# A change to a kernel

A Trainium2 kernel in raw Bass. Each change is traced through the code before it is run; then its result is given, and at the end why.

## The inputs

From the reference program:

~~~python
kernel_name = 'mk_metaformer_d2_conv_nhwc768_r4_fcccb0'
~~~

The reference program's inputs, by name, type and shape:

~~~text
x: float32 [8, 16, 16, 192]
L0_conv_qkv_w: float32 [576, 192]
L0_conv_qkv_b: float32 [576]
L0_conv_proj_w: float32 [192, 192]
L0_conv_proj_b: float32 [192]
L0_conv_rel_pos_h: float32 [27, 16]
L0_conv_rel_pos_w: float32 [27, 16]
L0_ffn_Wg: float32 [192, 8]
L0_ffn_bg: float32 [8]
L0_ffn_W1: float32 [8, 192, 768]
L0_ffn_b1: float32 [8, 768]
L0_ffn_W2: float32 [8, 768, 192]
L0_ffn_b2: float32 [8, 192]
L1_conv_qkv_w: float32 [144, 48]
L1_conv_proj_w: float32 [192, 192]
L1_conv_proj_b: float32 [192]
L1_ffn_gate_w: float32 [8, 192]
L1_ffn_w1: float32 [8, 192, 768]
L1_ffn_b1: float32 [8, 768]
L1_ffn_w2: float32 [8, 768, 192]
L1_ffn_b2: float32 [8, 192]
~~~

## The kernel

This version passes the check below. Parts that the changes do not touch are left out, as marked.

~~~python
from contextlib import ExitStack
import concourse.bass as bass
from concourse import mybir
F32 = mybir.dt.float32
F32R = mybir.dt.float32r
BF16 = mybir.dt.bfloat16
F16 = mybir.dt.float16
I32 = mybir.dt.int32
ALU = mybir.AluOpType
ACT = mybir.ActivationFunctionType
AX = mybir.AxisListType
P = 128
IMGS, SIDE, C = 8, 16, 192
PIX = SIDE * SIDE
T = IMGS * PIX
TILES = T // P
KC = 96
# ... lines 18 to 21 left out
WS, NH, HD = 14, 12, 16
WA = WS * WS
WAH = WA // 2
NBD = SIDE * (SIDE - WS)
NBC = (SIDE - WS) * WS
# ... lines 27 to 42 left out
DIL = (1, 2, 3)
GRP, GCH = 4, C // 4
SPU = 8
E, F, FT = 8, 768, 768 // P
SLOTS = 42
# ... lines 48 to 51 left out
def build(nc, a, out):
    ctx = ExitStack()
    with ctx:
# ... lines 55 to 64 left out
        qkvd = dram("qkvd", [HD, 3 * len(DIL) * SPU, GRP, PIX])
        y1d = dram("y1d", [GRP * len(DIL) * SPU, PIX, HD])
        x_sb = sb("x_sb", [P, TILES, C])
# ... lines 68 to 87 left out
        qq = sb("qq", [P, 6144], F32R)
        kk = sb("kk", [P, 6144], F32R)
        pk = sb("pk", [P, NH, PADS], F32R)
        nm = sb("nm", [HC, 2, BT], F32R)
        gw = sb("gw", [P, 2, TILES])
        gidx = sb("gidx", [P, SLOTS], I32)
        sidx = sb("sidx", [P, SLOTS], I32)
        gcur = sb("gcur", [P, 3], I32)
        scur = sb("scur", [P, 3], I32)
        te = sb("te", [1, SLOTS], I32)
        rt = sb("rt", [P, 2816])
        totb = sb("totb", [P, 2, P], BF16)
        hotb = sb("hotb", [P, 2 * TILES * E], BF16)
        hotb_v = hotb[:, :].rearrange("p (c e) -> p c e", e=E)
        ROUTE_STEPS = [0]
        ps = ctx.enter_context(nc.psum_tensor("ps", [P, 8, 512], F32))
# ... lines 104 to 110 stand in the diff
        trib, iotb, onesb, iotsb = (CST[n].bitcast(BF16) for n in ("tri", "iot", "ones", "slots"))
        maskb = CST["mask"].bitcast(BF16).rearrange("p (h n) -> p h n", h=2)
        def ar(word, shape, parts=P):
            n = 1
            for s in shape:
                n *= s
            v = arena[0:parts, word:word + n]
            names = "abcd"[:len(shape)]
            if len(shape) > 1:
                v = v.rearrange(f"p ({' '.join(names)}) -> p {' '.join(names)}",
                                **{k: s for k, s in zip(names, shape)})
            return v
# ... lines 123 to 132 left out
        src_hi = ar(0, [3, BT]).bitcast(F32R)
        src_lo = ar(3 * BT, [3, BT]).bitcast(F32R)
        rel_hi = ar(6 * BT, [3, BT]).bitcast(F32R)
        rel_lo = ar(9 * BT, [3, BT]).bitcast(F32R)
        src_w = ar(12 * BT, [3, BT])
        rel_w = ar(15 * BT, [3, BT])
        pa = [ar(9216 + 1144 * i, [2, 2 * WA]) for i in range(EXPS)]
        pb = [ar(9216 + 1144 * i + 784, [3, NB]) for i in range(EXPS)]
        v0 = [ar(16080 + 1020 * i, [5, NH, VW]) for i in range(2)]
        relt = [ar(18120 + 1568 * i, [WS, H0 * WS]) for i in range(2)]
        ck, cq, cpt = ar(9216, [BT]), ar(9728, [BT]), ar(10240, [PADS])
        kq, kx = ar(10480, [NH]), ar(10492, [NH])
# ... lines 145 to 154 left out
        w1a = ar(0, [E, F])
        w1b = ar(E * F, [E, F // 2])
        w2s = ar(E * W1C, [E, FT, C])
        xn2 = w2s[:, E - 2:E].rearrange("p e f c -> p (e f c)")[:, 0:2 * TPB * C]\
            .rearrange("p (u t c) -> p u t c", u=2, t=TPB)
        raw = [ar(E * W1C + (E - 1) * W2C + W2C - (2 - u) * P, [P]) for u in range(2)]
# ... lines 161 to 163 left out
        hidT = [ar(E * F * 3 // 2 + F * r, [FT, P]) for r in range(3)]
# ... lines 165 to 168 left out
        yt = ar(0, [TILES, 2, C])
        q0 = qq[:, :].rearrange("p (c h n) -> p c h n", c=CPB, h=HC)
        k0 = kk[:, :].rearrange("p (c h n) -> p c h n", c=CPB, h=HC)
        S = {}
        def s_(name):
            if name not in S:
                S[name] = sem(name)
            return S[name]
        def blocks_of(v):
            return v.rearrange("p (b i y x) -> p b i y x", b=BLKS, i=2, y=SIDE)
# ... lines 179 to 187 left out
        def ln_moments(v, n, bs):
# ... lines 189 to 201 left out
            nc.vector.tensor_scalar(veps[:, bs[0]:bs[-1] + 1], mv[:, bs[0]:bs[-1] + 1, :, 1], LN_EPS[n], None, ALU.add)\
                .then_inc(s_("ln_eps"), 1)
        def ln_power(pool, n, bs):
            pool.wait_ge(s_("ln_eps"), turn_of(n, bs))
            nc.gpsimd.tensor_tensor(rstd[:, bs[0]:bs[-1] + 1], veps[:, bs[0]:bs[-1] + 1],
                                    CST["power"].unsqueeze(2).broadcast_to([P, len(bs), TPB]), ALU.pow)\
                .then_inc(s_("ln_root"), 1)
        def ln_refine(v, n, bs):
# ... lines 210 to 212 left out
            nc.vector.scalar_tensor_tensor(w, r, -0.5, r, ALU.mult, ALU.mult).then_inc(s_("ln_step"), 1)
            v.wait_ge(s_("ln_step"), turn * 2 - 1)
            nc.vector.tensor_tensor(w, w, e, ALU.mult).then_inc(s_("ln_step"), 1)
            v.wait_ge(s_("ln_step"), turn * 2)
            nc.vector.scalar_tensor_tensor(r, w, 1.5, r, ALU.add, ALU.mult).then_inc(s_("ln_rstd"), 1)
            v.wait_ge(s_("ln_rstd"), turn)
        def normalise_tile(to, b, j):
            return nc.vector.tensor_scalar(to, x_sb[:, b * TPB + j, :], mv[:, b, j, 0:1], rstd[:, b, j:j + 1],
                                           ALU.subtract, ALU.mult)
# ... lines 222 to 227 left out
        def block_scales(v, n, b):
            ln_refine(v, n, range(b, b + 1))
            nc.vector.scalar_tensor_tensor(offset[:, b], mv[:, b, :, 0], -1.0, rstd[:, b], ALU.mult, ALU.mult)\
# ... lines 231 to 239 left out
        def ln_transpose(pe, b):
# ... lines 241 to 243 left out
            for k in range(2):
                for j in range(TPB):
                    last = nc.tensor.transpose(ps[0:KC, b % 2 * 2 + k, j * P:(j + 1) * P],
                                               xn[:, b % 2, j, k * KC:(k + 1) * KC], ident)
# ... lines 248 to 257 left out
        def nx_transpose(pe, l, b):
# ... lines 259 to 268 left out
            for k in range(2):
                for j in range(TPB):
                    last = nc.tensor.transpose(ps[0:KC, nx_bank(l, b) + k, j * P:(j + 1) * P],
                                               x_sb[:, b * TPB + j, k * KC:(k + 1) * KC], ident)
            last.then_inc(s_("nx_transposed"), 1)
        def nx_copy(act, l, b):
# ... lines 275 to 277 left out
            elif l == 0:
                act.wait_ge(s_("misc_full"), FULL["v1", BLKS - 1])
            u = nx_bank(l, b)
            nc.scalar.activation(xnTb[b % 2][:, :, :], ps[0:KC, u:u + 2, :], ACT.Copy).then_inc(s_("nx_copied"), 1)
        def raw_logits(pe, l, b):
            pe.wait_ge(s_("nx_copied"), l * BLKS + b + 1)
            for k in range(2):
                for j in range(TPB):
                    last = nc.tensor.matmul(ps[32 * j:32 * j + E, nx_bank(l, b), 0:P], wg[l][:, k, :],
                                            xnTb[b % 2][:, k, j * P:(j + 1) * P], start=k == 0, stop=k == 1,
                                            skip_group_check=True)
# ... lines 289 to 295 left out
        def router_logits(pe, l, b):
            pe.wait_ge(s_("raw_copied"), l * BLKS + b + 1)
            nc.tensor.transpose(ps[:, LOGITS, b * P:b * P + RAW_ROWS], raw[b % 2][0:RAW_ROWS],
                                ident[0:RAW_ROWS, 0:RAW_ROWS]).then_inc(s_("logits_mm"), 1)
        def window_pieces(s):
            rest = s[:, 2 * WA:BT].rearrange("p (i n) -> p i n", i=2)
            return (s[:, 0:2 * WA].rearrange("p (i y x) -> p i y x", i=2, x=WS),
                    rest[:, :, 0:NBD].rearrange("p i (y x) -> p i y x", x=SIDE - WS),
                    rest[:, :, NBD:NB1].rearrange("p i (y x) -> p i y x", x=WS))
        def natural_pieces(s):
            v = s.rearrange("p (i y x) -> p i y x", i=2, y=SIDE)
            return v[:, :, 0:WS, 0:WS], v[:, :, :, WS:SIDE], v[:, :, WS:SIDE, 0:WS]
# ... lines 308 to 314 left out
        FRONT = ("x0", "x1", "t0", "t2", "r0", "r1", "t1", "r2", "v0", "v1")
        EARLY = ("x0", "x1", "t0", "t2", "r0", "r1", "t1")
        def misc_uses():
            for n, kind in enumerate(FRONT):
                yield kind, 0, n, n
            for n, kind in enumerate(EARLY):
                yield kind, 1, 10 + 2 * n, 10 + 2 * n + (kind == "r0")
            yield "m", 0, 18.5, 18.5
            for b in range(BLKS):
# ... lines 324 to 327 left out
                if b + 1 < BLKS:
                    yield "r2", b + 1, at(0, 2), at(2, 0)
                    yield "v0", b + 1, at(6, 0), at(6, 0)
                    yield "v1", b + 1, at(9, 0), at(9, 0)
                if b + 2 < BLKS:
                    yield "x0", b + 2, at(3, 0), at(3, 0)
# ... lines 334 to 369 left out
        def stores(kind):
            lo, hi = slice(0, H0), slice(H0, NH)
            q_hi, q_lo = slice(0, HD), slice(QLO, QLO + HD)
            k_hi, k_lo = slice(0, HD), slice(HD, 2 * HD)
            rh, rw = slice(QREL, QREL + WS), slice(QREL + WS, QREL + 2 * WS)
            lh, lw = slice(QRELLO, QRELLO + WS), slice(QRELLO + WS, QRELLO + 2 * WS)
# ... lines 376 to 388 left out
        def store(eng, kind, b):
            for to, rows, heads, src, m, p0, p1 in stores(kind):
                eng.dma_start(to[b, rows, heads].rearrange("r h n -> h r n"), src[p0:p1, m].bitcast(F32))\
# ... lines 392 to 396 left out
        def attn0_sync(sp):
            def load(b, cc):
# ... lines 399 to 406 left out
                hs = slice(cc * HC, (cc + 1) * HC)
# ... lines 408 to 492 left out
        def attn0_vector(v):
# ... lines 494 to 507 left out
            def centre_router_weights(bank):
                for l in range(2):
                    sums = ps[0:KC, bank, 5 * KC + l * E:5 * KC + (l + 1) * E].unsqueeze(1).broadcast_to([KC, 2, E])
                    nc.vector.scalar_tensor_tensor(wg[l][:], sums, -1.0 / C, wg[l][:], ALU.mult, ALU.add)\
                        .then_inc(s_("wg_centred"), 1)
            def values(b, g):
# ... lines 514 to 521 left out
                nc.vector.tensor_tensor(v0[b % 2][0:NB, 4, hs, 0:HD],
                                        ps[0:NB, bank, 4 * KC:5 * KC].rearrange("p (h c) -> p h c", c=HD),
                                        bias[0:NB], ALU.add).then_inc(s_("dve_emptied"), 1)
# ... lines 525 to 591 left out
        def attn0_tensor(pe):
            mm = nc.tensor.matmul
# ... lines 594 to 684 left out
            def values_product(n, part):
                b, g = n // (NH // HP), n % (NH // HP)
                pe.wait_ge(s_("os_ready"), n)
                pe.wait_ge(s_(EMPTIED["v1", b][0]), EMPTIED["v1", b][1])
# ... lines 689 to 766 left out
            pe.wait_ge(s_(EMPTIED["v1", 0][0]), EMPTIED["v1", 0][1])
# ... lines 768 to 994 left out
        COLS = 2 * TILES
# ... lines 996 to 1014 left out
        def moe_sync(sp, l):
            if l == 0:
                sp.wait_ge(s_("pv_done"), GROUPS)
            else:
                sp.wait_ge(s_("y1_out"), 16 * 4 * len(DIL))
# ... lines 1020 to 1038 left out
        def moe_vector(v, l):
# ... lines 1040 to 1052 left out
            logits, masked, shifted, place, ex = (tmp(TILES, E) for _ in range(5))
# ... lines 1054 to 1058 left out
            pos, row, tile_, place_, slab = (tmp(COLS) for _ in range(5))
# ... lines 1060 to 1071 left out
            rev = CST["rev"].unsqueeze(1).broadcast_to([P, TILES, E])
# ... lines 1073 to 1076 left out
            step(vec.tensor_tensor(logits, ps[:, LOGITS, :].rearrange("p (t n) -> p t n", t=TILES)[:, :, 0:E],
                                   per_token(rstd[:, :, :].rearrange("p b j -> p (b j)")), ALU.mult))
            step(vec.tensor_tensor(logits, logits, bg[l][:].unsqueeze(1).broadcast_to([P, TILES, E]), ALU.add))
            for k, (src, value) in enumerate(((logits, top), (masked, second))):
                step(vec.tensor_reduce(value, src, AX.X, ALU.max))
                step(vec.tensor_tensor(place, src, per_token(value), ALU.is_equal))
                step(vec.tensor_tensor(place, place, rev, ALU.mult))
                step(vec.tensor_reduce(best, place, AX.X, ALU.max))
                step(vec.tensor_tensor(hot[:, k], place, per_token(best), ALU.is_equal))
                if k == 0:
                    vec.tensor_tensor(shifted, logits, per_token(top), ALU.subtract).then_inc(s_("shifted"), 1)
                    step(vec.scalar_tensor_tensor(masked, hot[:, 0], -1e30, logits, ALU.mult, ALU.add))
# ... lines 1089 to 1092 left out
            step(vec.tensor_scalar(counts.bitcast(I32), ps[:, RANKS, COLS * E:COLS * E + E], float(P - 1), None, ALU.add))
            step(vec.tensor_scalar(counts.bitcast(I32), counts.bitcast(I32), 7, None, ALU.logical_shift_right))
            step(vec.tensor_copy(tiles, counts.bitcast(I32)))
            step(vec.tensor_tensor(below, CST["lt"].rearrange("p (a b) -> p a b", a=E),
                                   tiles.unsqueeze(1).broadcast_to([P, E, E]), ALU.mult))
            step(vec.tensor_reduce(first_tile, below, AX.X, ALU.add))
            vec.tensor_tensor(end, first_tile, tiles, ALU.add)
            step(vec.tensor_scalar(base, first_tile, float(P), None, ALU.mult))
            step(vec.tensor_tensor(slot, ps[:, RANKS, 0:COLS * E].rearrange("p (c e) -> p c e", e=E), per_column(base),
                                   ALU.add))
            step(vec.tensor_tensor(slot, slot, hot_flat, ALU.mult))
            step(vec.tensor_reduce(pos, slot, AX.X, ALU.add))
            step(vec.tensor_copy(row.bitcast(I32), pos))
            vec.tensor_scalar(tile_.bitcast(I32), row.bitcast(I32), 7, None, ALU.logical_shift_right)
            step(vec.tensor_scalar(pos.bitcast(I32), row.bitcast(I32), P - 1, None, ALU.bitwise_and))
            place16 = place_.bitcast(F16)[:, 0:COLS].rearrange("p (q c) -> p q c", c=PIECE)
            slab16 = slab.bitcast(F16)[:, 0:COLS].rearrange("p (q c) -> p q c", c=PIECE)
            vec.tensor_copy(place16.rearrange("p q c -> p (q c)"), pos.bitcast(I32))
# ... lines 1111 to 1115 left out
            vec.tensor_tensor(ids, slots16.unsqueeze(1).broadcast_to([P, PIECES1, SLOTS, PIECE]),
                              slab16.unsqueeze(2).broadcast_to([P, PIECES1, SLOTS, PIECE]), ALU.is_equal)\
# ... lines 1118 to 1120 left out
            vec.tensor_tensor(ids, ids, tok16.unsqueeze(2).broadcast_to([P, PIECES1, SLOTS, PIECE]), ALU.mult)\
# ... lines 1122 to 1124 left out
            step(vec.tensor_tensor(over, CST["iots"][0:1].unsqueeze(2).broadcast_to([1, SLOTS, E - 1]),
                                   end[0:1, 0:E - 1].unsqueeze(1).broadcast_to([1, SLOTS, E - 1]), ALU.is_ge))
            v.wait_ge(s_("tables_mm"), l + 1)
            step(vec.tensor_copy(low, ps[:, TABLES, SLOTS:2 * SLOTS]))
            step(vec.tensor_tensor(table, ps[:, TABLES, 0:SLOTS], low, ALU.add))
            vec.tensor_scalar(gidx[:], table, -1.0, 0.0, ALU.add, ALU.max).then_inc(s_("routed"), 1)
            step(vec.tensor_reduce(owner, over, AX.X, ALU.add))
            vec.tensor_copy(te[:], owner).then_inc(s_("te_ready"), 1)
            step(vec.tensor_scalar(low, low, 0.0, None, ALU.is_gt))
            vec.tensor_scalar(empty, table, 0.0, 4.0 * T, ALU.is_equal, ALU.mult)
            step(vec.scalar_tensor_tensor(twice, table, 2.0, low, ALU.mult, ALU.add))
            step(vec.scalar_tensor_tensor(sidx[:], twice, -2.0, empty, ALU.add, ALU.add))
            v.wait_ge(s_("exp_gates"), l + 1)
            step(vec.tensor_reduce(total, ex, AX.X, ALU.add))
            step(vec.reciprocal(gw[:, 0], total))
            step(vec.tensor_tensor(place, ex, hot[:, 1], ALU.mult))
            step(vec.tensor_reduce(share, place, AX.X, ALU.add))
            step(vec.tensor_tensor(gw[:, 1], share, gw[:, 0], ALU.mult))
            if l == 1:
                step(vec.tensor_tensor(total, gw[:, 0], gw[:, 1], ALU.add))
                step(vec.tensor_scalar(total, total, 1e-9, None, ALU.add))
                step(vec.reciprocal(total, total))
                step(vec.tensor_tensor(gw[:], gw[:], total.unsqueeze(1).broadcast_to([P, 2, TILES]), ALU.mult))
# ... lines 1148 to 1152 left out
            def result(n, trip, r):
# ... lines 1154 to 1156 left out
                vec.tensor_tensor(ys[r], product(r), b2s[:, e, :], ALU.add).then_inc(s_("y_ready"), 1)
# ... lines 1158 to 1188 left out
            for b in range(BLKS):
                v.wait_ge(s_(f"y_in{b}"), 16 * (l + 1))
                for k in range(2):
                    if k:
                        v.wait_ge(s_("first_added"), l * BLKS + b + 1)
                    for t in range(b * TPB, (b + 1) * TPB):
                        last = vec.scalar_tensor_tensor(x_sb[:, t], yt[:, t, k], gw[:, k, t:t + 1], x_sb[:, t],
                                                        ALU.mult, ALU.add)
# ... lines 1197 to 1204 left out
        def moe_tensor(pe, l):
            n0 = l * MT
            mm = nc.tensor.matmul
# ... lines 1208 to 1211 left out
            for _ in range(4):
                mm(ps[:, 2, :], ident, cst[:, 0:BT], start=True, stop=True)
            pe.wait_ge(s_("hot_ready"), l + 1)
            flat = hotb_v.rearrange("p c e -> p (c e)")
            for h in range(2):
                last = mm(ps[:, TOTALS, h:h + 1], flat[:, h * P:(h + 1) * P], onesb[:, 0:1], start=True, stop=True)
            last.then_inc(s_("totals_mm"), 1)
            mm(ps[:, RANKS, 0:COLS * E], trib, flat, start=True, stop=False, skip_group_check=True)
            pe.wait_ge(s_("totals_out"), l + 1)
            for h in range(2):
                last = mm(ps[:, RANKS, 0:COLS * E + E], totb[:, h], maskb[:, h], start=False, stop=h == 1,
                          skip_group_check=True)
            last.then_inc(s_("ranks_mm"), 1)
            for _ in range(6):
                mm(ps[:, 0, :], ident, cst[:, 0:BT], start=True, stop=True)
            for c in range(COLS):
                if c % PIECE == 0:
                    pe.wait_ge(s_("hots_ready"), (l * COLS + c) // PIECE + 1)
                k = c // TILES
                last = mm(ps[:, TABLES, k * SLOTS:(k + 1) * SLOTS], rowhot[:, c // PIECE, :, c % PIECE],
                          ids[:, c // PIECE, :, c % PIECE],
                          start=c % TILES == 0, stop=c % TILES == TILES - 1)
            last.then_inc(s_("tables_mm"), 1)
            for _ in range(4):
                mm(ps[:, 0, :], ident, cst[:, 0:BT], start=True, stop=True)
            def gathered(n, trip, r):
                pe.wait_ge(s_(f"gathered{r}"), (trip + 1 + l * TRIPS) * 16)
                nc.tensor.transpose(arrived(r)[:, 0], xg[r][:, 0:KA], ident)
                nc.tensor.transpose(arrived(r)[:, 1], xg[r][:, KA:2 * P], ident)\
                    .then_inc(s_("trx_done"), 1)
            def upper(n, r, first):
# ... lines 1243 to 1246 left out
                for f in range(FT):
                    last = mm(hidden(r, f), wcura[r][:, f * P:(f + 1) * P], xgT[r][:, 0, :], start=f < 2, stop=False,
                              skip_group_check=True)
                last.then_inc(s_("upper_done"), 1)
            def lower(n, r):
                pe.wait_ge(s_("wcurb_ready"), n + 1)
                for f in range(FT):
                    rows = slice(f % 2 * KB, (f % 2 + 1) * KB)
                    last = mm(hidden(r, f), wcurb[r][rows, f // 2 * P:(f // 2 + 1) * P], xgT[r][rows, 1, :], start=False,
                              stop=f >= FT - 2, skip_group_check=True)
                last.then_inc(s_("up_done"), 1)
            def down(n, r):
                e = pe.value_load(te[0:1, bass.ds(n - n0, 1)], min_val=0, max_val=E - 1)
                pe.wait_ge(s_("hid_ready"), n + 1)
                for f in range(FT):
                    last = mm(product(r), hidT[r][:, f, :], w2s[:, e, f, :], start=f == 0, stop=f == FT - 1)
# ... lines 1263 to 1279 left out
        def moe_scalar(act, l):
# ... lines 1281 to 1284 left out
            act.wait_ge(s_("shifted"), l + 1)
            nc.scalar.activation(rt[:, 4 * TILES * E:5 * TILES * E], rt[:, 2 * TILES * E:3 * TILES * E], ACT.Exp)\
# ... lines 1287 to 1305 left out
        def moe_pool(pool, l):
            def held(kind, before):
                pool.wait_ge(s_(f"held{kind}"), before)
                nc.gpsimd.tensor_tensor(credit[0:1, 12 + kind:13 + kind], credit[0:1, 0:1], credit[0:1, 0:1], ALU.add)\
# ... lines 1310 to 1327 left out
            for b in range(BLKS):
# ... lines 1329 to 1335 left out
                for cols, src in ((slice(0, C), slice(0, C)), (slice(C, 2 * P), slice(KA, C))):
                    pool.dma_start(rows[:, :, cols], normed(1, b)[:, :, src]).then_inc(s_(f"xn_kept{b % 2}"), 16)
# ... lines 1338 to 1355 left out
        QR = SIDE // 4
        QPIX = QR * SIDE
        QKV_UNITS = 12
        NEIGH = [(dy, dx) for dx in (0, -1, 1) for dy in (-1, 0, 1)]
        NN = len(NEIGH)
        LAST_FIRST = range(len(DIL) - 1, -1, -1)
        TERMS = 6
        def position(i):
            return len(DIL) - 1 - i
        def halo(d):
# ... lines 1366 to 1387 stand in the diff
        mx1 = rt[:, 3 * NN * QPIX:3 * NN * QPIX + QPIX]
        sm1 = [rt[:, 3 * NN * QPIX + (1 + i) * QPIX:3 * NN * QPIX + (2 + i) * QPIX] for i in range(3)]
        yT = [rt[0:KC + 1, u * 2 * BT:(u + 1) * 2 * BT].rearrange("p (k n) -> p k n", k=2) for u in range(2)]
        SCORES, SUMS = ((6, 7), (0, 1), (4, 5)), (2, 6, 0)
        def unit_of(t):
# ... lines 1393 to 1396 left out
        STORES = QKV_UNITS // len(DIL)
        def store_qkv(eng, phase):
            for k in range(STORES):
                unit, n = STORES * phase + k, ((2 - phase) * STORES + k) * UNIT
                eng.wait_ge(s_("qkv_staged"), 2 * unit + 2)
                eng.dma_start(qkvd[:, n:n + UNIT].rearrange("c n g x -> c n (g x)"), stage[:, unit])\
                    .then_inc(s_(f"qkv_out{phase}"), 16)
# ... lines 1404 to 1412 stand in the diff
                to = dst[i][quarter * 32:(quarter + 1) * 32, :, row:row + hi - lo, :]
                eng.dma_start(to.rearrange("p c y x -> p c (y x)"), src[:, :, lo * SIDE:hi * SIDE])\
# ... lines 1415 to 1432 stand in the diff
            for i, t in ((1, 0), (1, 1), (2, 2)):
                load_qkv(sp, i, t)
            sp.wait_ge(s_("qkv_out2"), 16 * STORES)
            for i, t in ((0, 0), (0, 1), (1, 2), (0, 2)):
                load_qkv(sp, i, t)
            for i in LAST_FIRST:
                sp.wait_ge(s_("acc_ready"), position(i) + 1)
                for quarter in range(4):
                    dst = y1d.rearrange("(g i b) (q n) c -> i q b g (n c)", i=3, b=SPU, q=4)[i, quarter]
                    sp.dma_start(dst, acc[i][quarter * 32:(quarter + 1) * 32]).then_inc(s_("y1_out"), 16)
            sp.wait_ge(s_("y1_out"), 16 * 12)
            flat = y1d.rearrange("s n c -> (s n c)").rearrange("(t p c) -> p t c", p=P, c=C)
            for b in range(BLKS):
                sp.dma_start(yl[:, b * TPB:(b + 1) * TPB], flat[:, b * TPB:(b + 1) * TPB])\
                    .then_inc(s_(f"yl_in{b}"), 16)
# ... lines 1448 to 1454 stand in the diff
            store_qkv(pool, 2)
        def attn1_vector(v):
            vec = nc.vector
            def shifted(t, i, n):
                d, (dy, dx) = DIL[i], NEIGH[n]
                x0, w = columns(d, dx)
                return t[i][:, :, d + dy * d:d + dy * d + QR, x0 + dx * d:x0 + dx * d + w]
            def in_columns(t, i, n):
                x0, w = columns(DIL[i], NEIGH[n][1])
                return t.rearrange("p c (y x) -> p c y x", x=SIDE)[:, :, :, x0:x0 + w]
            def products(i, col):
                pos = position(i)
                if col == 0:
                    v.wait_ge(s_(f"q_in{i}"), 4 * 16)
# ... lines 1469 to 1477 stand in the diff
            def scores(i):
                pos = position(i)
                v.wait_ge(s_("sc_copied"), pos + 1)
                vec.tensor_reduce(mx1, sc[i].rearrange("p (n x) -> p x n", n=NN), AX.X, ALU.max).then_inc(s_("soft"), 1)
                v.wait_ge(s_("soft"), pos + 1)
                vec.tensor_tensor(by_neighbour(sc[i]), by_neighbour(sc[i]), mx1.unsqueeze(1).broadcast_to([P, NN, QPIX]),
                                  ALU.subtract).then_inc(s_("sc_ready"), 1)
            def weights(i):
                pos = position(i)
                v.wait_ge(s_("ex_ready"), pos + 1)
                vec.tensor_reduce(sm1[i], sc[i].rearrange("p (n x) -> p x n", n=NN), AX.X, ALU.add).then_inc(s_("norm"), 1)
                v.wait_ge(s_("norm"), 3 * pos + 1)
                vec.reciprocal(sm1[i], sm1[i]).then_inc(s_("norm"), 1)
                v.wait_ge(s_("norm"), 3 * pos + 2)
                vec.tensor_tensor(by_neighbour(sc[i]), by_neighbour(sc[i]), sm1[i].unsqueeze(1).broadcast_to([P, NN, QPIX]),
                                  ALU.mult).then_inc(s_("norm"), 1)
                v.wait_ge(s_("norm"), 3 * pos + 3)
            def value_product(i, n, to):
                x0, w = columns(DIL[i], NEIGH[n][1])
# ... lines 1497 to 1503 stand in the diff
                if m >= TERMS:
                    v.wait_ge(s_("pv_sum"), m - TERMS + 1)
                return term[m % TERMS]
            def values(i):
                v.wait_ge(s_(f"v_in{i}"), 4 * 16)
# ... lines 1509 to 1528 stand in the diff
            scores(2)
            products(0, 0)
            weights(2)
            values(2)
            products(0, 1)
            products(0, 2)
            scores(1)
            weights(1)
            values(1)
            scores(0)
            weights(0)
            values(0)
            for u in range(2):
                vec.memset(rt[KC:KC + 1, u * 2 * BT:u * 2 * BT + BT], 1.0).then_inc(s_("y_ones"), 1)
            for b in range(BLKS):
                v.wait_ge(s_("proj1_mm"), b + 1)
                xs = x_sb[:, b * TPB:(b + 1) * TPB, :].rearrange("p (h t) c -> p h t c", h=2)
                u = b % 2 * 2
                nc.vector.tensor_tensor(xs, xs, ps[:, u:u + 2, 0:2 * C].rearrange("p h (t c) -> p h t c", t=2), ALU.add)\
                    .then_inc(s_("proj1_out"), 1)
                v.wait_ge(s_("proj1_out"), b + 1)
# ... lines 1550 to 1553 left out
        def attn1_tensor(pe):
            mm = nc.tensor.matmul
            for b in range(BLKS):
                ln_transpose(pe, b)
            for t in range(2 * QKV_UNITS):
                image, u = unit_of(t)
                pair = t % 2
                if t < 2:
                    pe.wait_ge(s_("tp_free"), 2 * pair + 2)
                else:
                    pe.wait_ge(s_("qkv_staged"), t - 1)
                for g in range(2):
                    at = (2 * pair + g) * BT + image * PIX
                    last = mm(ps[0:KC, 4 + pair, g * PIX:(g + 1) * PIX], wqkv1[:, u % 3, :], xnT_v[:, u // 3, at:at + PIX],
                              start=True, stop=True)
                last.then_inc(s_("qkv_mm"), 1)
            def channel_sums(i):
                pos = position(i)
                if pos == 2:
                    pe.wait_ge(s_("qkv_staged"), 2 * QKV_UNITS)
# ... lines 1574 to 1597 stand in the diff
            neighbour_sums(2)
            channel_sums(0)
            neighbour_sums(1)
            neighbour_sums(0)
            def transpose(b):
# ... lines 1603 to 1605 left out
                for k in range(2):
                    for j in range(TPB):
                        last = nc.tensor.transpose(ps[0:KC, 4 + b % 2 * 2 + k, j * P:(j + 1) * P],
                                                   yl[:, b * TPB + j, k * KC:(k + 1) * KC], ident)
# ... lines 1610 to 1623 left out
            for _ in range(12):
                nc.tensor.matmul(ps[:, 4, :], ident, cst[:, 0:BT], start=True, stop=True)
# ... lines 1626 to 1641 left out
        def attn1_scalar(act):
# ... lines 1643 to 1647 left out
            for t in range(2 * QKV_UNITS):
# ... lines 1649 to 1651 left out
            def copy_scores(i):
                pos = position(i)
                for bank, cols, count in ((SCORES[pos][0], slice(0, 6 * QPIX), 2), (SCORES[pos][1], slice(6 * QPIX, NN * QPIX), 3)):
                    act.wait_ge(s_("qk_sum"), 3 * pos + count)
                    last = nc.scalar.activation(sc[i][:, cols], ps[:, bank, 0:cols.stop - cols.start], ACT.Copy)
                last.then_inc(s_("sc_copied"), 1)
            def exponentials(i):
                act.wait_ge(s_("sc_ready"), position(i) + 1)
# ... lines 1660 to 1666 stand in the diff
                    .then_inc(s_("acc_ready"), 1)
            copy_scores(2)
            exponentials(2)
            copy_scores(1)
            value_sums(2)
# ... lines 1672 to 1698 left out
        def _(sp):
# ... lines 1700 to 1708 left out
            for i, name in enumerate(("relh", "relw")):
# ... lines 1710 to 1731 left out
        def _(v):
# ... lines 1733 to 1739 left out
            nc.vector.tensor_scalar(keys, keys, HD ** -0.5, None, ALU.mult).then_inc(s_("wqk_ready"), 1)
            nc.vector.tensor_scalar(bqk0[P // 2:P, 1:2], bqk0[P // 2:P, 1:2], HD ** -0.5, None, ALU.mult)\
                .then_inc(s_("wqk_ready"), 1)
            nc.vector.tensor_scalar(bqk0[:, 2:3], bqk0[:, 2:3], HD ** -0.5, None, ALU.mult).then_inc(s_("wqk_ready"), 1)
            ln_moments(v, 0, rest)
            v.wait_ge(s_("pad_in"), 32)
            nc.vector.tensor_scalar(kq[0:R_MAX + 1], kq[0:R_MAX + 1], HD ** -0.5, None, ALU.mult).then_inc(s_("pad_step"), 1)
# ... lines 1747 to 1752 left out
            nc.vector.tensor_tensor(pk[0:R_MAX + 1], cpt[0:R_MAX + 1].unsqueeze(1).broadcast_to([R_MAX + 1, NH, PADS]),
                                    kx[0:R_MAX + 1].unsqueeze(2).broadcast_to([R_MAX + 1, NH, PADS]), ALU.add)\
# ... lines 1755 to 1776 left out
        def _(pool):
            for k, (name, n) in enumerate((("down_done", 2),)):
# ... lines 1779 to 1785 left out
def window_tokens():
    import numpy as np
    y, x = np.divmod(np.arange(PIX), SIDE)
    order = [(y < WS) & (x < WS), x >= WS, (y >= WS) & (x < WS)]
    own = np.concatenate([np.flatnonzero(m) for m in order])
    block = np.concatenate([own[:WA], PIX + own[:WA], own[WA:], PIX + own[WA:]])
    return np.concatenate([b * BT + block for b in range(BLKS)])
def layout(i):
# ... lines 1794 to 1825 left out
    for l, n in enumerate((("L0_ffn_W1", "L0_ffn_b1", "L0_ffn_W2", "L0_ffn_b2"),
# ... lines 1827 to 1833 left out
    tok, img = tok[:BT] % PIX, tok[:BT] // PIX
    y, x = np.divmod(np.arange(PIX), SIDE)
# ... lines 1836 to 1845 left out
    py, px = np.divmod(np.arange(WA), WS)
# ... lines 1847 to 1850 left out
    edge = SIDE - WS
    for n in range(2):
        for m in range(1, 4):
# ... lines 1854 to 1857 left out
            cp[r, :WA] = ((px < edge) | (m == 2)) & ((py < edge) | (m == 1))
            cp[r, WA:] = 1
    o["cq"], o["ck"], o["cpad"] = cq, ck, cp
    p, e, s = np.arange(P), np.arange(E), np.arange(SLOTS)
    token = np.arange(TILES)[None, :] * P + p[:, None]
    col = np.arange(2 * TILES * E)
    sums = np.zeros((2, P, 2 * TILES * E + E), f)
    for h in range(2):
        sums[h, :, :col.size] = (p[:, None] % E == col % E) & (p[:, None] // E + h * TILES < col // E)
        sums[h, :, col.size:] = p[:, None] % E == e
    def halfwords(v):
        bits = np.ascontiguousarray(v, f).view(np.uint32) >> 16
        return np.ascontiguousarray(bits.astype(np.uint16)).view(f)
    tok16 = np.tile(token + 1, (1, 2))
    half = np.concatenate([np.tile(np.repeat(p, 8), (P, 1)), np.tile(np.repeat(s, 8), (P, 1)), tok16], 1)
    o["hc"] = np.ascontiguousarray(half.astype(np.float16)).view(f)
    o["cst"] = np.concatenate([
# ... lines 1875 to 1881 stand in the diff
    import concourse.bacc as bacc
    from concourse.bass_utils import run_bass_kernel_spmd
    arrays = layout({k: np.asarray(v) for k, v in inputs.items()})
    nc = bacc.Bacc("TRN2", target_bir_lowering=False, num_devices=1)
    aps = {k: nc.dram_tensor(f"in_{k}", v.shape, mybir.dt.from_np(v.dtype), kind="ExternalInput").ap()
# ... lines 1887 to 1892 left out
    return natural.reshape(IMGS, SIDE, SIDE, C)
~~~

## The check

Each version is built for the chip and then run in the instruction-level simulator with its race detector on. The run must end, and the outputs must be finite and agree with the reference within bounds. A version can fail by a data race, a semaphore race, a deadlock, NaN or inf, wrong values, a read of memory that it has not written, or a refusal by the build. The simulator fills memory that was never written with NaN and refuses most reads of bytes that still belong to an earlier tile.

## Change 1, to the kernel above

~~~diff
--- before.py
+++ after.py
@@ -104,7 +104,7 @@
         at = 0
         CST, CST_AT = {}, {}
         for name, n in (("ident", 128), ("rev", E), ("lt", E * E), ("tok", TILES), ("iots", SLOTS), ("ones", 1), ("power", 1),
-                        ("tri", P // 2), ("iot", P // 2), ("mask", 2 * TILES * E + E), ("slots", SLOTS // 2)):
+                        ("tri", P // 2), ("iot", P // 2), ("mask", 2 * TILES * E + E), ("slots", SLOTS // 2), ("fold", 32)):
             CST[name], CST_AT[name] = cst[:, at:at + n], at
             at += n
         ident = CST["ident"]
@@ -1366,22 +1366,23 @@
             return QR + 2 * d
         def columns(d, dx):
             return max(0, -dx * d), SIDE - d * abs(dx)
-        k1, v1, k_edges = [], [], []
+        CHQ = HD // 4
+        k1 = [kk[:, i * CHQ * PIX:(i + 1) * CHQ * PIX].rearrange("p (c y x) -> p c y x", c=CHQ, x=SIDE).bitcast(F32)
+              for i in range(len(DIL))]
+        v1, edges = [], []
         at1 = 0
         for d in DIL:
             n = HD * halo(d) * SIDE
-            for views, home in ((k1, kk), (v1, qq)):
-                rows_ = home[:, at1:at1 + n].rearrange("p (c y x) -> p c y x", c=HD, x=SIDE)
-                views.append(rows_.bitcast(F32))
-                k_edges += [rows_[0:32, :, 0:d, :], rows_[96:P, :, QR + d:QR + 2 * d, :]]
+            rows_ = qq[:, at1:at1 + n].rearrange("p (c y x) -> p c y x", c=HD, x=SIDE)
+            v1.append(rows_.bitcast(F32))
+            edges += [rows_[0:32, :, 0:d, :], rows_[96:P, :, QR + d:QR + 2 * d, :]]
             at1 += n
         q_home = [pk[:, :, :].rearrange("p h n -> p (h n)").bitcast(F32)[:, k * HD * QPIX:(k + 1) * HD * QPIX] for k in range(2)]
         q_home.append(xn[:, :, :, :].rearrange("p u t c -> p (u t c)")[:, 0:HD * QPIX])
-        q1 = [home.rearrange("p (c y x) -> p c y x", c=HD, x=SIDE) for home in q_home]
+        q1 = [home.rearrange("p (c y x) -> p c y x", c=CHQ, x=SIDE) for home in q_home]
         stage = ar(0, [QKV_UNITS, GRP * PIX], KC)
-        prod = ar(QKV_UNITS * GRP * PIX, [NN, HD, QPIX])
+        prod = ar(QKV_UNITS * GRP * PIX, [NN, CHQ, PIX])
         term = [ar(k * HD * QPIX, [HD, QPIX]) for k in range(TERMS)]
-        second_term = ar(TERMS * HD * QPIX, [HD, QPIX])
         acc = [ar((TERMS + 1 + i) * HD * QPIX, [QPIX * HD]) for i in range(3)]
         yl = xt_(0, [TILES, C])
         sc = [rt[:, i * NN * QPIX:(i + 1) * NN * QPIX] for i in range(3)]
@@ -1404,9 +1405,13 @@
         def load_qkv(eng, i, t):
             d = DIL[i]
             dst = (q1, k1, v1)[t]
-            src = qkvd[:, (i * 3 + t) * SPU:(i * 3 + t + 1) * SPU].rearrange("c b g x -> (b g) c x")
-            edge = d if t else 0
-            for quarter in range(4):
+            units = slice((i * 3 + t) * SPU, (i * 3 + t + 1) * SPU)
+            src = qkvd[:, units].rearrange("c b g x -> (b g) c x")
+            for quarter in range(4 if t < 2 else 0):
+                eng.dma_start(dst[i][quarter * 32:(quarter + 1) * 32].rearrange("p c y x -> p c (y x)"),
+                              src[:, quarter * CHQ:(quarter + 1) * CHQ]).then_inc(s_(f"{'qkv'[t]}_in{i}"), 16)
+            edge = d
+            for quarter in range(4 if t == 2 else 0):
                 lo = max(0, quarter * QR - edge)
                 hi = min(SIDE, (quarter + 1) * QR + edge)
                 row = lo - (quarter * QR - edge)
@@ -1415,18 +1420,22 @@
                     .then_inc(s_(f"{'qkv'[t]}_in{i}"), 16)
         def clear_edges(act):
             zero = CST["lt"][:, 0:1]
-            for edge in k_edges:
+            for edge in edges:
                 parts = edge.shape[0]
                 nc.scalar.activation(edge, zero[0:parts].unsqueeze(2).unsqueeze(3).broadcast_to(list(edge.shape)), ACT.Copy)\
                     .then_inc(s_("edges_clear"), 1)
         def clear_columns(v):
             rows_ = prod.rearrange("p n c (y x) -> p n (c y) x", x=SIDE)
             d = max(DIL)
+            nc.vector.memset(prod[:, 0:NN:3, :, 0:d * SIDE], 0.0)
+            nc.vector.memset(prod[:, 2:NN:3, :, (SIDE - d) * SIDE:PIX], 0.0).then_inc(s_("rows_clear"), 1)
+            v.wait_ge(s_("rows_clear"), 1)
             nc.vector.memset(rows_[:, 3:6, :, 0:d], 0.0)
-            nc.vector.memset(rows_[:, 6:9, :, SIDE - d:SIDE], 0.0)
+            nc.vector.memset(rows_[:, 6:9, :, SIDE - d:SIDE], 0.0).then_inc(s_("columns_clear"), 1)
+            v.wait_ge(s_("columns_clear"), 1)
         def attn1_sync(sp):
             store_qkv(sp, 0)
-            sp.wait_ge(s_("edges_clear"), len(k_edges))
+            sp.wait_ge(s_("edges_clear"), len(edges))
             sp.wait_ge(s_("qkv_out0"), 16 * STORES)
             load_qkv(sp, 2, 1)
             sp.wait_ge(s_("qkv_out1"), 16 * STORES)
@@ -1448,7 +1457,7 @@
         def attn1_pool(pool):
             for b in range(BLKS):
                 ln_power(pool, 2, range(b, b + 1))
-            pool.wait_ge(s_("edges_clear"), len(k_edges))
+            pool.wait_ge(s_("edges_clear"), len(edges))
             pool.wait_ge(s_("qkv_out0"), 16 * STORES)
             load_qkv(pool, 2, 0)
             store_qkv(pool, 1)
@@ -1469,9 +1478,13 @@
                     v.wait_ge(s_(f"k_in{i}"), 4 * 16)
                 if pos:
                     v.wait_ge(s_("qk_sum"), 3 * (pos - 1) + col + 1)
-                x0, w = columns(DIL[i], NEIGH[3 * col][1])
+                d = DIL[i]
                 for n in range(3 * col, 3 * col + 3):
-                    last = vec.tensor_tensor(in_columns(prod[:, n], i, n), q1[i][:, :, :, x0:x0 + w], shifted(k1, i, n), ALU.mult)
+                    dy, dx = NEIGH[n]
+                    (y0, h), (x0, w) = columns(d, dy), columns(d, dx)
+                    last = vec.tensor_tensor(prod[:, n].rearrange("p c (y x) -> p c y x", x=SIDE)[:, :, y0:y0 + h, x0:x0 + w],
+                                             q1[i][:, :, y0:y0 + h, x0:x0 + w],
+                                             k1[i][:, :, y0 + dy * d:y0 + dy * d + h, x0 + dx * d:x0 + dx * d + w], ALU.mult)
                 last.then_inc(s_("qk_prod"), 1)
             def by_neighbour(s):
                 return s.rearrange("p (n x) -> p n x", n=NN)
@@ -1497,7 +1510,7 @@
                 weight = sc[i][:, n * QPIX:(n + 1) * QPIX].rearrange("p (y x) -> p y x", x=SIDE)[:, :, x0:x0 + w]
                 return vec.tensor_tensor(in_columns(to, i, n), shifted(v1, i, n),
                                          weight.unsqueeze(1).broadcast_to([P, HD, QR, w]), ALU.mult)
-            made, pairs = [0], [0]
+            made = [0]
             def next_term():
                 m = made[0]
                 made[0] += 1
@@ -1509,20 +1522,8 @@
                 if position(i) == 0:
                     for phase in range(3):
                         v.wait_ge(s_(f"qkv_out{phase}"), 16 * STORES)
-                    for n in range(NN):
-                        value_product(i, n, next_term()).then_inc(s_("pv_term"), 1)
-                    return
-                for col in range(3):
-                    value_product(i, 3 * col + 2, next_term()).then_inc(s_("pv_term"), 1)
-                    a_ = next_term()
-                    if pairs[0]:
-                        v.wait_ge(s_("pv_term"), made[0] - 2)
-                    value_product(i, 3 * col, a_)
-                    value_product(i, 3 * col + 1, second_term).then_inc(s_("pair"), 1)
-                    pairs[0] += 1
-                    v.wait_ge(s_("pair"), pairs[0])
-                    vec.tensor_tensor(in_columns(a_, i, 3 * col), in_columns(a_, i, 3 * col), in_columns(second_term, i, 3 * col),
-                                      ALU.add).then_inc(s_("pv_term"), 1)
+                for n in range(NN):
+                    value_product(i, n, next_term()).then_inc(s_("pv_term"), 1)
             for i in (2, 1):
                 for col in range(3):
                     products(i, col)
@@ -1574,24 +1575,25 @@
                 for col in range(3):
                     pe.wait_ge(s_("qk_prod"), 3 * pos + col + 1)
                     to = ps[:, SCORES[pos][col // 2], col % 2 * 3 * QPIX:(col % 2 + 1) * 3 * QPIX]
-                    for c in range(HD):
-                        last = mm(to.rearrange("p (n x) -> p n x", n=3), ident, prod[:, 3 * col:3 * col + 3, c, :],
-                                  start=c == 0, stop=c == HD - 1)
+                    for c in range(CHQ):
+                        for q in range(4):
+                            last = mm(to[q * 32:(q + 1) * 32].rearrange("p (n x) -> p n x", n=3), CST["fold"],
+                                      prod[:, 3 * col:3 * col + 3, c, q * QPIX:(q + 1) * QPIX],
+                                      start=c == 0, stop=c == CHQ - 1, skip_group_check=True)
                     last.then_inc(s_("qk_sum"), 1)
             made = [0]
             def neighbour_sums(i):
                 pos = position(i)
-                terms = [n // 3 for n in range(NN)] if pos == 0 else [n // 2 for n in range(6)]
-                for k, col in enumerate(terms):
+                for n in range(NN):
                     m = made[0]
                     made[0] += 1
                     pe.wait_ge(s_("pv_term"), m + 1)
-                    x0, w = columns(DIL[i], NEIGH[3 * col][1])
+                    x0, w = columns(DIL[i], NEIGH[n][1])
                     for half in range(2):
                         cs = slice(half * HD // 2, (half + 1) * HD // 2)
                         src = term[m % TERMS][:, cs].rearrange("p c (y x) -> p (c y) x", x=SIDE)[:, :, x0:x0 + w]
                         dst = ps[:, SUMS[pos] + half, :].rearrange("p (r x) -> p r x", x=SIDE)[:, :, x0:x0 + w]
-                        last = mm(dst, ident, src, start=k == 0, stop=k == len(terms) - 1, skip_group_check=True)
+                        last = mm(dst, ident, src, start=n == 0, stop=n == NN - 1, skip_group_check=True)
                     last.then_inc(s_("pv_sum"), 1)
             channel_sums(2)
             channel_sums(1)
@@ -1660,7 +1662,7 @@
                 nc.scalar.activation(sc[i], sc[i], ACT.Exp, scale=HD ** -0.5).then_inc(s_("ex_ready"), 1)
             def value_sums(i):
                 pos = position(i)
-                act.wait_ge(s_("pv_sum"), (9, 15, 21)[pos])
+                act.wait_ge(s_("pv_sum"), NN * (pos + 1))
                 u = SUMS[pos]
                 nc.scalar.activation(acc[i].rearrange("p (x c) -> p c x", c=HD),
                                      ps[:, u:u + 2, :].rearrange("p u (c x) -> p (u c) x", x=QPIX), ACT.Copy)\
@@ -1875,7 +1877,8 @@
         np.eye(P, dtype=f), np.tile((E - e).astype(f), (P, 1)), np.tile((e[None, :] < e[:, None]).astype(f).reshape(-1), (P, 1)),
         (token + 1).astype(f), np.tile(s.astype(f), (P, 1)), halfwords(np.ones((P, 2))),
         np.full((P, 1), -0.5, f), halfwords(p[:, None] < p[None, :]),
-        halfwords(np.tile(p, (P, 1))), halfwords(np.concatenate(list(sums), 1)), halfwords(np.tile(s, (P, 1)))], 1)
+        halfwords(np.tile(p, (P, 1))), halfwords(np.concatenate(list(sums), 1)), halfwords(np.tile(s, (P, 1))),
+        np.tile(np.eye(32, dtype=f), (P // 32, 1))], 1)
     return {k: np.ascontiguousarray(o[k]) for k in INPUTS}
 def kernel(**inputs):
     import numpy as np
~~~

### Trace

1. Hunks in order.
- `("fold", 32)` joins the CST list; `cst` views grow by 32 words.
- `k1` becomes three unpadded `kk` views of CHQ=4 channels by 256 pixels. `v1` keeps its halo in `qq`, and `edges` holds only `v1` edges. `q1` and `prod` are reshaped. `second_term` goes.
- `load_qkv` splits q and k by channel quarter and v by row quarter.
- `clear_columns` gains row memsets and the semaphores `rows_clear` and `columns_clear`.
- The two `edges_clear` waits use `len(edges)`.
- `products` crops rows and columns.
- `values` drops pairing and `pair`.
- `channel_sums` multiplies by `fold` into four 32-partition slices of the SCORES banks.
- `neighbour_sums` takes nine terms, and `value_sums` waits for `NN * (pos + 1)`.
- The host appends the fold matrix.

2. Constants. Widths are 128+8+64+16+42+1+1+64+64+264+21 = 673, so `fold` is words 673..705. The host list has the same order: eye, rev, lt, tok, iots, ones, power, tri, iot, mask, slots, then `np.tile(np.eye(32), (4, 1))`, shape [128, 32]. The names and bytes agree. The declaration of `cst` is left out; whether its width follows the input array is not visible, and no fault is shown. Growth is 128 bytes per partition.

3. Sizes. `k1[i]` is `kk[:, i*1024:(i+1)*1024]`, ending at 3072 of 6144. `v1` takes 16·16·(6+8+10) = 6144 words, exactly `qq`. `q_home` pieces have 1024 words = 4·16·16. `prod` is 9·4·256 = 9216, as 9·16·64 was, at arena words 12288..21504. `stage` ends at 12288, so the two do not overlap.

4. Loads. For t=0 or 1 and quarter 3, the destination is partitions 96..127, shape [32, 4, 256]. The source is `src[:, 12:16]`, shape [32, 4, 256]. The partition is 32·quarter + (b g). Four DMAs give 64 on `q_in{i}` and `k_in{i}`, and `products` waits for `4 * 16` at col 0. The total counts every DMA on the semaphore, so no partial fill can meet it. For t=2, `edge = d` and four DMAs give 64 on `v_in{i}`, as `values` expects.

5. Can the k load overwrite live `kk` data, now that ScalarE clears nothing there? The load of `k1[2]` goes to `kk[2048:3072]` after `edges_clear` and `qkv_out0`. The former code wrote edge rows of words 1536..3584 before `edges_clear` could finish, so this range was already a write target by then. `qkv_out0` follows the layer-1 matmuls, which follow the earlier stages. What `xnT_v` occupies is left out; no printed line puts it in `kk`. The six clears of `edges` match `len(edges)` = 6 on both queues, and those are the ones `v1` needs.

6. Are all `prod` bytes read by TensorE written? NEIGH has dy = -1, 0, 1 innermost, so slots 0, 3, 6 have dy=-1. For i=2, d=3, `columns(3, -1)` gives y0=3, h=13. Rows 0..2 stay unwritten by the product, and `prod[:, 0:NN:3, :, 0:48]` is zeroed. Slots 2, 5, 8 have y0=0, h=13, and pixels 208..255 are zeroed. Slots 3..5 need columns 0..2 and slots 6..8 need 13..15; both are cleared. Slot 1 is written whole. For i=1, d=2, the unwritten rows 0..1 are still zero and row 2 is rewritten. For i=0 only row 0 stays zero. The processing order 2, 1, 0 shrinks the border, so no stale product is exposed.

7. Do the clears race? The row memsets touch different slots. The column memsets overlap the rows at corners, and stand behind `v.wait_ge(s_("rows_clear"), 1)`. VectorE's queue is strict FIFO, so the increment on the second memset follows the first. `columns_clear` reaches 1 before the first product. The call site is left out. The new range includes slots 0 and 2, within words 12288..15360, outside `yt` (0..6144) and `stage`; its ordering against the last reader there rests on an unseen call site that already ordered slots 3..8.

8. Product operands. For i=2, n=3 (dy=-1, dx=-1): output and q take rows 3..15, columns 3..15; k takes y0-3=0..12, x 0..12. For n=8 (+1,+1): q 0..12, k 3..15. All stay in bounds. Each operand is partition plus three free dimensions [4, 13, 13]; the old shifted k already had three unmergeable ones. Skipping border pixels leaves score 0, what a zero halo gave.

9. Fold matmul. For col=1, `to` is columns 192..384 of the first score bank. For c and q, the stationary is [128, 32], the moving [128, 3, 64], the output partitions 32q..32q+32, 192 columns. Output u at quarter q is the sum over four partition groups for pixels 64q..64q+63. Adding c=0..3 covers 16 channels, and the result has the row-quarter layout `sc` and `v1` use.

10. Does `start=c == 0` for q=1 wipe q=0's open sum? The Trainium skill's PSUM page puts the cleared region at one bank by the 32-partition quadrants written, so q=1 clears only partitions 32..63. When col=1 starts in the same bank, it clears bits of col 0's finished sum, not data. Start partitions 0/32/64/96 are legal column tiles. `raw_logits` interleaves starts over quadrants identically, with `skip_group_check=True`. All matmuls are full-height row tiles, so no two row tiles share a bank. The element types of `cst` and `arena` are left out, but `ident`, also from `cst`, multiplied the same `prod`.

11. `prod` reuse. At pos=1, col=0 the wait is `qk_sum` 1; at pos=2, col=2 it is 6. The increment sits on q=3, c=3, last in program order, and the TensorE page says matmuls complete in program order. So the reads of that column are over.

12. Value terms. Now 27 terms. m=6 waits `pv_sum` 1; m=15 waits 10; m=26 waits 21. The slot m%6 was last read by term m-6, whose increment is m-5. That matches `m - TERMS + 1`. TensorE waits `pv_term` m+1. The first term (n=0, dx=0) covers all columns in both SUMS banks with `start`; later narrower ones add. `stop` is on n=8. The removed `pair` waits guarded `second_term` and the in-place addition only, both gone.

13. Deadlock? VectorE does products 2 and 1, scores(2), then products(0,0), which waits `qk_sum` 4, supplied by `channel_sums(1)`. `values(2)` at m=6 needs `neighbour_sums(2)` to take term 0, and TensorE is there next. `channel_sums(0)` needs products(0,1) and (0,2), issued before scores(1). `values(1)` at m=15 waits 10, given by `neighbour_sums(1)` after it. ScalarE waits 9, 18, 27, and all are reached. The chain has no cycle.

14. PSUM sharing. Sums at pos 1 use banks 6 and 7, holding pos 0 scores; their first term comes after `scores(2)` had waited `sc_copied` 1. Sums at pos 2 use banks 0 and 1, copied before scores(1). Both are ordered. `acc` starts at word 7168, past the terms' end at 6144; `value_sums` follows terms that waited for all `qkv_out`, so `stage` is drained.

15. Weighing. No fault follows from the printed lines. The riskiest new access is the TensorE read of borders in `prod`, closed by the two row memsets and the shrinking d. Next is the four-quadrant accumulation, closed by quadrant-wise clearing. Remaining doubt lies in the unseen width of `cst` and the unseen call of `clear_columns`. The forecast is that the version will pass.

Verdict before the run: it passes the check (chance of passing: 84 in 100).

### Result

The version failed with a data race.

~~~text
RaceCondition: Single-core race (core 0)
WRITE(rt) without proper synchronization with prior op READ(rt) which is DVE instruction #687, but this WRITE is only synchronized with DVE instructions through #686.
Prior Instruction I-1885 : DVE TensorTensor wait:S[pv_sum]>=16 out=[dt.float32@arena_set+3073:[[21504, 128], [16, 64], [1, 15]]] in=[dt.float32@qq_set:[[6144, 128], [96, 16], [16, 4], [1, 15]], dt.float32@rt_set+193:[[2816, 128], [0, 16], [16, 4], [1, 15]]] op=AluOpType.mult  update:S[pv_term]++1
Current Instruction I-1896 : DVE Memset out=[dt.float32@rt_set+270336:[[2816, 1], [1, 512]]] mode=Const constant=1065353216  update:S[y_ones]++1
~~~

## Trying a fix

The prior operation, I-1885, reads `rt` from word 193 with width 15 and waits for `pv_sum` 16. That is `value_product(0, 3, ...)`, m=21: `sc[0]` word 3·64+1. The current one, I-1896, is the `y_ones` memset with u=0, writing words 0..511 of partition 96. The last wait in `values(0)` is m=26 on `pv_sum` 21, which proves terms 0..20 finished, hence DVE #686. Terms 21..25 also read memset words (n=3..7). Before the change, the last `v.wait_ge(s_("pair"), pairs[0])` stood behind earlier products; dropping it with the pairing removed that order. The repair must supply completion of the products that read memset words before the memsets. A `pv_term` wait there does so once, without stalls inside `values`. The second memset touches words 1024..1535 of `sc[1]` and `sc[2]`, whose readers are already covered.

~~~diff
--- before.py
+++ after.py
@@ -1540,4 +1540,5 @@
             weights(0)
             values(0)
+            v.wait_ge(s_("pv_term"), NN * len(DIL))
             for u in range(2):
                 vec.memset(rt[KC:KC + 1, u * 2 * BT:u * 2 * BT + BT], 1.0).then_inc(s_("y_ones"), 1)
~~~

Each of the 27 value products increments `pv_term` once, so a wait for 9·3 holds the memsets until every read of `sc[0]` is over. All increments stand earlier in the same queue and need `pv_sum` 21 at most, so no cycle arises. Other reuse of `rt`, `term` and `acc` likely follows `pv_sum`, `acc_ready` or the projection. The remaining risk is a later hidden race or wrong values from the new fold, neither shown by the printed lines. Chance of passing: 88 in 100.

The patched version passed the check.

The run confirms that the race is gone and no other shows in the simulator; the patched version was not run on a chip. The wait cures the fault and keeps the whole change. It asks for one term more than the overlap needs: n=8 reads words 512..575, which neither memset writes, so 26 would do. What the try says of other reuse of `rt`, `term` and `acc` rests partly on left-out lines; for that only the run speaks.

## Why change 1 failed

The rule, from the message: being earlier on DVE's queue does not order a read before a later write; a wait or an explicit drain must cover the read's completion. In the passing kernel the last `v.wait_ge(s_("pair"), pairs[0])` followed all nine weight reads of `values(0)`, and the addition behind it reads no weights.

On a chip, the Trainium skill's VectorE model holds an instruction whose output starts in another quadrant than the last SBUF output until all earlier Vector instructions finish. The memset starts at partition 96, the products at 0, so harm is not expected there (not run). Message and page differ on this.

The trace in hindsight. Step 12 went wrong: "The removed `pair` waits guarded `second_term` and the in-place addition only, both gone." It assumed that a wait protects only the buffers named beside it. `value_product` also reads `sc[i]` in `rt`. The next VectorE lines after `values(0)` are the printed memsets of `rt[KC:KC + 1, ...]`; no step visited them. Step 12 had even computed that m=26 waits 21, which leaves m=21..26 unconfirmed. Step 15's "No fault follows from the printed lines" is false for the same reason: the products, their waits and the memsets are all printed.

Step 5 also overreached. Inside words 1536..3584 the former edge clears touched only the edge rows, on partitions 0..31 and 96..127, so they do not show that all of `kk[2048:3072]` was already a write target that early. The runs report nothing there.

The fold layout, border zeroing, quadrant clearing and `qk_sum` and `pv_sum` counts recount correctly, and the patched version passed with them unchanged.

To carry over. When a change deletes a same-engine completion wait, list every operand read or written before it, not just the removed buffer, and find the next conflicting access to each. Check that some remaining wait, directly or through another engine, still covers the last of those earlier accesses that conflicts.
